# A change to a kernel

A Trainium2 kernel in raw Bass. Each change is traced through the code before it is run; then its result is given, and at the end why.

## The inputs

From the reference program:

~~~python
kernel_name = 'mk_vit_tower_d2_tok_img768_r4_172b73'
~~~

The reference program's inputs, by name, type and shape:

~~~text
x: float32 [128, 3, 64, 64]
L0_tok_ln_gamma: float32 [3840]
L0_tok_ln_beta: float32 [3840]
L0_tok_W: float32 [192, 3840]
L0_tok_b: float32 [192]
L0_attn_w_qkv: float32 [576, 192]
L0_attn_b_qkv: float32 [576]
L0_attn_w_proj: float32 [192, 192]
L0_attn_b_proj: float32 [192]
L0_ffn_gate_w: float32 [192, 4]
L0_ffn_gate_b: float32 [4]
L0_ffn_gate_center: float32 [4]
L0_ffn_w1: float32 [4, 192, 768]
L0_ffn_b1: float32 [4, 768]
L0_ffn_w2: float32 [4, 768, 192]
L0_ffn_b2: float32 [4, 192]
L1_attn_w_key: float32 [512, 192]
L1_attn_w_value: float32 [512, 192]
L1_attn_w_query: float32 [512, 192]
L1_attn_w_gate: float32 [8, 192]
L1_attn_w_out: float32 [192, 512]
L1_ffn_w_fc: float32 [192, 6144]
L1_ffn_w_proj: float32 [6144, 192]
L1_ffn_w_gate: float32 [192, 8]
~~~

## The kernel

This version passes the check below. Parts that the changes do not touch are left out, as marked.

~~~python
from contextlib import ExitStack
import concourse.bass as bass
from concourse import mybir
F32 = mybir.dt.float32
BF16 = mybir.dt.bfloat16
I32 = mybir.dt.int32
I16 = mybir.dt.int16
U32 = mybir.dt.uint32
ALU = mybir.AluOpType
ACT = mybir.ActivationFunctionType
AX = mybir.AxisListType
IMGS, CH, SIDE = 128, 3, 64
# ... lines 13 to 62 left out
def build(nc, x_strips, x_blocks, tok_w, tok_w_un, tok_gb, tok_b, consts, qkv_w, qkv_b, proj_w, proj_b,
          gate0_w, gate0_b, ffn0_a, ffn0_b, ffn0_2, ffn0_b2, lin_q, lin_kT, lin_vT, lin_oT, lin_gT,
          gate1_w, ffn1_a, ffn1_b, ffn1_2, rows0, rows1, made0, made1, out):
    with ExitStack() as ctx:
# ... lines 67 to 69 left out
        def sem(name):
            if name not in sems:
                sems[name] = ctx.enter_context(nc.semaphore(name))
            return sems[name]
# ... lines 74 to 275 left out
        def _(sp):
# ... lines 277 to 306 left out
            for c in range(2):
                sp.dma_start(wnat[0:96, 5 + c, :], proj_w[96 * c:96 * c + 96, :]).then_inc(sem("wnat_in"), 16)
            for c in range(2):
                sp.dma_start(proj_b_col[:, c:c + 1], proj_b[:, 96 * c:96 * c + 96].rearrange("o a -> a o")).then_inc(sem("bias_in"), 16)
            sp.dma_start(b1_rows[:], ffn0_b[K1:K1 + 1, :].rearrange("o (a b) -> (o a) b", b=128)).then_inc(sem("bias_in"), 16)
            sp.dma_start(gate_w0[0][:], gate0_w[0:128, :]).then_inc(sem("gate_in"), 16)
            sp.dma_start(gate_w1[0][0:K1], gate0_w[128:DIM, :]).then_inc(sem("gate_in"), 16)
            sp.dma_start(gate_b[:], gate0_w[DIM:DIM + 1, :].to_broadcast([128, E0])).then_inc(sem("gate_in"), 16)
            sp.dma_start(gate_c[:], gate0_b.to_broadcast([128, E0])).then_inc(sem("gate_in"), 16)
            sp.dma_start(gate_w0[1][:], gate1_w[0:128, :]).then_inc(sem("gate_in"), 16)
            sp.dma_start(gate_w1[1][0:K1], gate1_w[128:DIM, :]).then_inc(sem("gate_in"), 16)
            sp.wait_ge(sem("cst_in"), 32)
            sp.dma_start(made0[TOKS:TOKS + 128 * TILES0, :].rearrange("(k p) c -> p k c", p=128),
                         cst[:, C_ID:C_ID + DIM].unsqueeze(1).to_broadcast([128, TILES0, DIM])).then_inc(sem("made_set"), 16)
            sp.wait_ge(sem("pool_set"), 2)
            sp.dma_start(made1[0:2 * TOKS, :].rearrange("(k p) c -> p k c", p=128),
                         pbc[:, 0, :].unsqueeze(1).to_broadcast([128, 2 * NTOK, DIM])).then_inc(sem("made_set"), 16)
            def rows_out(F):
                for i in range(4):
                    sp.wait_ge(sem("xn_act"), 4 * (1 + F["n"]) + i + 1)
                    sp.dma_start(F["src"].rearrange("(b t) c -> b t c", t=NTOK)[:, 4 * i:4 * i + 4, :],
                                 xn[:, 4 * i:4 * i + 4, :]).then_inc(sem(f"rows_out{F['n']}"), 16)
            def weights_of(F, u, e):
                sp.dma_start(w_up[:, u, 0:HID], F["w1a"][:, bass.ds(e, HID)]).then_inc(sem(f"up_in{u}"), 16)
                for half in range(2):
                    sp.dma_start(w_up[64 * half:64 * half + 64, u, HID:UPW],
                                 F["w1b"][0:K1, bass.ds(e + half * (HID // 2), HID // 2)]).then_inc(sem(f"up_in{u}"), 16)
            def up_weights(F):
                n = F["n"]
                sp.wait_ge(sem(f"tiles_ready{n}"), 1)
                sp.wait_ge(sem(f"x_ps{n}"), 3)
                for k in range(min(F["E"], 6), F["tiles"]):
                    if k >= 6:
                        sp.wait_ge(sem(f"a_ps{n}"), 2 * (k - 5))
                    if n and k == 12:
                        late_set()
                    weights_of(F, k % 6, sp.value_load(te_i[0:1, 0, k:k + 1], min_val=0, max_val=HID * (F["E"] - 1)))
            def late_set():
                sp.wait_ge(sem("shares"), 1)
                sp.dma_start(shares[0:2 * TOKS, :].rearrange("(p k) c -> p (k c)", p=128),
                             pk[:].rearrange("p t s -> p (t s)")).then_inc(sem("shares_out"), 16)
                sp.wait_ge(sem("pool_set"), 6)
                sp.dma_start(late[0:TOKS + 128, :].rearrange("(k p) c -> p k c", p=128),
                             pbc[:, 0, :].unsqueeze(1).to_broadcast([128, NTOK + 1, DIM])).then_inc(sem("made_set"), 16)
            def outputs_in(F):
                n = F["n"]
                for u in range(3):
                    sp.wait_ge(sem(f"y_st{n}{u}"), 16 * ((F["tiles"] - LATE * n + 2 - u) // 3))
                made = F["made"][0:F["sel"] * TOKS, :].rearrange("(b r) c -> b r c", b=IMGS)
                pieces = 8 if n else 4
                per = F["sel"] * NTOK // pieces
                for i in range(pieces):
                    r = slice(per * i, per * (i + 1))
                    sp.dma_start(got[n][:, r, :], made[:, r, :]).then_inc(sem(f"back_{i}"), 16)
            sp.wait_ge(sem("wTr_ready"), 4)
            sp.dma_start(F0["w2"], ffn0_2).then_inc(sem("ffn_in0"), 16)
            sp.dma_start(b2_all, ffn0_b2.to_broadcast([128, E0 * DIM])).then_inc(sem("ffn_in0"), 16)
            sp.wait_ge(sem("o_ps"), 4)
            for k in range(E0):
                weights_of(F0, k, HID * k)
            for c in range(2):
                sp.wait_ge(sem("h_row"), c + 1)
                sp.dma_start(made0[0:TOKS, :].rearrange("(b t) c -> b t c", t=NTOK)[:, 8 * c:8 * c + 8, :],
                             h[:, 8 * c:8 * c + 8, :]).then_inc(sem("made_set"), 16)
            rows_out(F0)
            up_weights(F0)
            for dst, src in ((wqn, lin_q), (wkT0, lin_kT[0:128]), (wkT1[0:K1], lin_kT[128:DIM]), (wvT0, lin_vT[0:128]),
                             (wvT1[0:K1], lin_vT[128:DIM]), (woT, lin_oT), (wgT0, lin_gT[0:128]), (wgT1[0:K1], lin_gT[128:DIM])):
                sp.dma_start(dst, src).then_inc(sem("lin_in"), 16)
            outputs_in(F0)
            for k in range(6):
                sp.wait_ge(sem("a_ps0"), 2 * (TILES0 - (TILES0 - 1 - k) % 6))
                weights_of(F1, k, HID * k)
            for e in range(0, E1, 2):
                a, b = e * HCH * DIM, (e + 2) * HCH * DIM
                sp.dma_start(F1["w2"][:, a:b], ffn1_2[:, a:b]).then_inc(sem("ffn_in1"), 16)
            rows_out(F1)
            up_weights(F1)
            outputs_in(F1)
            for u in range(3):
# ... lines 387 to 392 stand in the diff
                sp.dma_start(out[:, a:b, :], h[:, a:b, :]).then_inc(sem("out_done"), 16)
            sp.wait_ge(sem("out_done"), 16 * len(STORES))
        @block.gpsimd
        def _(pool):
            steps = [0]
            def link(ins):
                steps[0] += 1
                ins.then_inc(sem("pool_step"), 1)
                pool.wait_ge(sem("pool_step"), steps[0])
            pool.memset(xT1[K1:128, :], 1.0).then_inc(sem("pool_set"), 1)
            pool.wait_ge(sem("pool_set"), 1)
            link(pool.memset(wnat[96:128, 5:7, :], 0.0))
            link(pool.memset(pbc[:, 0, :], 0.0))
            for w in gate_w1:
                pool.memset(w[K1:128], 0.0).then_inc(sem("pool_set"), 1)
            pool.memset(wnat[64:128, 4, :], 0.0).then_inc(sem("pool_set"), 1)
            pool.wait_ge(sem("pool_set"), 4)
            pool.wait_ge(sem("w_row"), 1)
            for n, (P, b) in enumerate(TRIPLES + [(None, 0), (None, 1)]):
                half = slice(3 * (n % 2), 3 * (n % 2) + 3)
                if n < 8:
                    k = w_chunk(P, b)
                    if n < 2:
                        link(pool.tensor_copy(sum_g[:, half], wg[:, k:k + 3, :]))
                    else:
                        link(pool.tensor_tensor(sum_g[:, half], sum_g[:, half], wg[:, k:k + 3, :], ALU.add))
                if n >= 2:
                    pool.wait_ge(sem("beta_scaled"), n + 1)
                    pool.tensor_tensor(sum_b[:, half], sum_b[:, half], prod[:, half], ALU.add).then_inc(sem("beta_added"), 1)
            pool.wait_ge(sem("beta_added"), 8)
            for s in (sum_g, sum_b):
                link(pool.tensor_tensor(s[:, 0:3, :], s[:, 0:3, :], s[:, 3:6, :], ALU.add))
                link(pool.tensor_tensor(s[:, 0, :], s[:, 0, :], s[:, 1, :], ALU.add))
                pool.tensor_tensor(s[:, 0, :], s[:, 0, :], s[:, 2, :], ALU.add).then_inc(sem("w_sums"), 1)
            pool.wait_ge(sem("o_ps"), 4)
            pool.memset(aqT1[K1:K1 + 3], 1.0).then_inc(sem("pool_set"), 1)
            def exchange(F):
                n, N = F["n"], F["tiles"]
                def load(k):
                    pool.indirect_dma_start(sx[:, k % 6], None, F["src"],
                                            bass.IndirectOffsetOnAxis(from_i[:, k:k + 1], 0)).then_inc(sem(f"sx_in{k % 6}"), 16)
                pool.wait_ge(sem(f"rows_out{n}"), 64)
                pool.wait_ge(sem("places"), 2 * n + 1)
                for k in range(10):
                    if k >= 6:
                        pool.wait_ge(sem(f"x_ps{n}"), k - 5)
                    load(k)
                pool.wait_ge(sem("places"), 2 * n + 2)
                pool.wait_ge(sem("made_set"), 64)
                for k in range(N - LATE * n):
                    pool.wait_ge(sem(f"y_out{n}"), k + 1)
                    pool.indirect_dma_start(F["made"], bass.IndirectOffsetOnAxis(to_i[:, k:k + 1], 0), yo[:, k % 3],
                                            None, compute_op=(ALU.add, ALU.bypass)[n]).then_inc(sem(f"y_st{n}{k % 3}"), 16)
                    if k + 10 < N:
                        pool.wait_ge(sem(f"x_ps{n}"), k + 5)
                        load(k + 10)
                    if n and k == 14:
                        pool.wait_ge(sem("shares_out"), 16)
                        for x in range(LATE):
                            pool.indirect_dma_start(share[:, x:x + 1], None, shares,
                                                    bass.IndirectOffsetOnAxis(to_i[:, N - LATE + x:N - LATE + x + 1], 0)
                                                    ).then_inc(sem("share_in"), 16)
            exchange(F0)
            pool.memset(pbc[:, 0, :], 0.0).then_inc(sem("pool_set"), 1)
            exchange(F1)
            pool.wait_ge(sem("made_set"), 80)
            for k in range(TILES1 - LATE, TILES1):
                pool.wait_ge(sem("y_out1"), k + 1)
                if k > TILES1 - LATE:
                    pool.wait_ge(sem(f"y_st1{(k - 1) % 3}"), 16 * ((k - 1) // 3 + 1))
                pool.indirect_dma_start(late, bass.IndirectOffsetOnAxis(late_i[:, k - TILES1 + LATE:k - TILES1 + LATE + 1], 0), yo[:, k % 3],
                                        None, compute_op=ALU.add).then_inc(sem(f"y_st1{k % 3}"), 16)
        @block.scalar
        def _(act):
            steps = [0]
            def link(ins):
                steps[0] += 1
                ins.then_inc(sem("act_step"), 1)
                act.wait_ge(sem("act_step"), steps[0])
            act.wait_ge(sem("gb_in"), 16)
# ... lines 473 to 1087 left out
        def _(dve):
# ... lines 1089 to 1521 left out
                                       by_expert(F), ALU.mult))
                link(dve.tensor_reduce(tot[:, 0:per], inc.rearrange("p (e s) -> p s e", e=E), AX.X, ALU.add))
                slot, tile, spot = (tot[:, x * per:x * per + per] for x in range(3))
                link(dve.tensor_scalar(tile, slot, 1 / 128, -0.49609375, ALU.mult, ALU.add))
                link(dve.tensor_scalar(tile, tile, ROUND, ROUND, ALU.add, ALU.subtract))
                link(dve.scalar_tensor_tensor(spot, tile, -128.0, slot, ALU.mult, ALU.add))
                hot = in_tile(F)
                wide = [128, per, N]
                dve.tensor_tensor(hot[:, :, 0, :], cst[:, C_TILE:C_TILE + N].unsqueeze(1).to_broadcast(wide),
                                  tile.unsqueeze(2).to_broadcast(wide), ALU.is_equal).then_inc(sem("hot"), 1)
                for c in range(per):
                    ins = dve.tensor_scalar(place[:, c, :], iota_bf[:], spot[:, c:c + 1], float(c + 1), ALU.is_equal, ALU.mult)
                    if c % 4 == 3:
                        ins.then_inc(sem("placed"), 1)
                tk = rt[0:1, 1280:1280 + (E - 1) * N].rearrange("p (e k) -> p e k", e=E - 1)
                link(dve.tensor_tensor(tk, cst[0:1, C_TILE:C_TILE + N].unsqueeze(1).to_broadcast([1, E - 1, N]),
                                       first[0:1, 1:E].unsqueeze(2).to_broadcast([1, E - 1, N]), ALU.is_gt))
                col, row, g = (rt[:, 256 + 40 * x:256 + 40 * x + N] for x in range(3))
                dve.wait_ge(sem("inverse_ps"), n + 1)
                link(dve.tensor_scalar(g, ps[:, 7, 0:N], 1.0, None, ALU.max))
                dve.tensor_scalar(col, ps[:, 7, 0:N], -1.0 - 0.5 * n, None, ALU.add)
                link(dve.reciprocal(g, g))
                link(dve.tensor_tensor(row, ps[:, 7, N:2 * N], g, ALU.mult))
                link(dve.scalar_tensor_tensor(row, row, float(per), col, ALU.mult, ALU.add))
                dve.tensor_scalar(from_i[:, 0:N], row, 1.0 / sel, 0.0, ALU.mult, ALU.max).then_inc(sem("places"), 1)
                link(dve.tensor_reduce(rt[0:1, 1600:1600 + N], tk.rearrange("p e k -> p k e"), AX.X, ALU.add))
                link(dve.tensor_tensor(rt[0:1, 1600:1600 + N], rt[0:1, 1600:1600 + N], own, ALU.add))
                dve.tensor_scalar(te_i[0:1, 0, 0:N], rt[0:1, 1600:1600 + N], float(HID), None, ALU.mult)
                if n == 0:
                    dve.tensor_scalar(te_i[0:1, 2, 0:N], rt[0:1, 1600:1600 + N], float(DIM), None, ALU.mult)
                    dve.tensor_scalar(te_i[0:1, 3, 0:N], rt[0:1, 1600:1600 + N], float(HCH), None, ALU.mult)
                dve.tensor_scalar(te_i[0:1, 1, 0:N], rt[0:1, 1600:1600 + N], float(HCH * DIM), None,
                                  ALU.mult).then_inc(sem(f"tiles_ready{n}"), 1)
                dump, none = rt[:, 1280:1280 + N], g
                pad = rt[:, 1324:1324 + LATE]
                link(dve.tensor_scalar(dump, cst[:, C_TILE:C_TILE + N], 128.0, cst[:, C_P + 1 + n:C_P + 2 + n], ALU.mult, ALU.add))
                link(dve.scalar_tensor_tensor(none, row, -0.75, dump, ALU.is_lt, ALU.mult))
                if n:
                    tail = slice(N - LATE, N)
                    link(dve.tensor_scalar(pad, row[:, tail], -0.75, cst[:, C_P + 1:C_P + 2], ALU.is_lt, ALU.mult))
                    dve.tensor_tensor(late_i[:], from_i[:, tail], pad, ALU.add)
                dve.scalar_tensor_tensor(to_i[:, 0:N], row, 0.5 * n, none, ALU.add, ALU.add).then_inc(sem("places"), 1)
                if n:
                    dve.wait_ge(sem("exp_out"), 2)
                    link(dve.tensor_scalar(c16, d16, 1.0, None, ALU.add))
                    link(dve.reciprocal(pk[:, :, 0], c16))
                    dve.tensor_tensor(pk[:, :, 1], d16, pk[:, :, 0], ALU.mult).then_inc(sem("shares"), 1)
            def weighted(start, end):
                for i in range(start, end):
                    dve.wait_ge(sem(f"back_{i}"), 32 if i < 4 else 16)
                    for s in range(2):
                        for t in range(2 * i, 2 * i + 2):
                            ins = dve.scalar_tensor_tensor(h[:, t, :], got[1][:, 2 * t + s, :], pk[:, t, s:s + 1], h[:, t, :], ALU.mult, ALU.add)
                        if s == 0:
                            link(ins)
                    ins.then_inc(sem("h_sum"), 1)
            def copies(F):
                n, N = F["n"], F["tiles"]
                def turned(k, u):
                    dve.wait_ge(sem(f"x_ps{n}"), k + 1)
                    at_least(dve, sem(f"a_ps{n}"), 2 * k - 10)
                    dve.tensor_copy(sT[:, u, 0:128], ps[:, 0, 0:128])
                    dve.tensor_copy(sT[0:64, u, 128:256], ps[0:64, 0, 128:256])
                    dve.tensor_copy(sT[64:128, u, 128:256], ps[0:64, 0, 128:256]).then_inc(sem(f"x_out{n}"), 1)
                def result(k, u, j):
                    if n == 0:
                        e = dve.value_load(te_i[0:1, 2, bass.ds(k, 1)], min_val=0, max_val=(E0 - 1) * DIM)
                    dve.wait_ge(sem(f"b_ps{n}"), k + 1)
                    at_least(dve, sem(f"y_st{n}{u % 3}"), 32 * j + 16 * (u // 3))
                    if n == 0:
                        ins = dve.tensor_tensor(yo[:, u % 3], ps[:, result_bank(k, N), 0:DIM], b2_all[:, bass.ds(e, DIM)], ALU.add)
                    elif isinstance(k, int) and k >= N - LATE:
                        x = k - N + LATE
                        ins = dve.tensor_scalar(yo[:, u % 3], ps[:, result_bank(k, N), 0:DIM], share[:, x:x + 1], None, ALU.mult)
                    else:
                        ins = dve.tensor_copy(yo[:, u % 3], ps[:, result_bank(k, N), 0:DIM])
                    ins.then_inc(sem(f"y_out{n}"), 1)
                def step(k, u, j):
                    for b in range(3):
                        if not isinstance(k, int) or k + 3 + b < N:
# ... lines 1602 to 1608 stand in the diff
                dve.wait_ge(sem(f"tiles_ready{n}"), 1)
                dve.wait_ge(sem(f"rows_out{n}"), 64)
                for k in range(3):
                    turned(k, k)
                triples_of(dve, N, step)
                if N % 3:
                    result(N - 1, (N - 1) % 6, (N - 1) // 6)
            layer_norms(ins)
            dve.wait_ge(sem("near_xn"), 5)
            route(F0)
            copies(F0)
            dve.wait_ge(sem("lin_in"), 128)
            dve.memset(k0bd, 0.0)
            dve.memset(v0bd, 0.0)
            dve.tensor_copy(wgx0, wgT0.unsqueeze(2).to_broadcast([128, 8, 16]))
            for w in (wkT1, wvT1, wgx1, first1):
                dve.memset(w[K1:128], 0.0)
            dve.tensor_copy(wgx1[0:K1], wgT1[0:K1].unsqueeze(2).to_broadcast([K1, 8, 16]))
            mean = ltmp[:, 16:20]
            link(dve.tensor_reduce(mean, wqn, AX.X, ALU.add))
            link(dve.tensor_scalar(mean, mean, -1 / DIM, None, ALU.mult))
            dve.tensor_tensor(wqn, wqn, mean.unsqueeze(2).to_broadcast([128, 4, DIM]), ALU.add).then_inc(sem("lin_set"), 1)
            for i in range(4):
                dve.wait_ge(sem(f"back_{i}"), 16)
                ins = ln_stats(4 * i, 4 * i + 4)
            layer_norms(ins)
            def plus_normed(start, end):
                for t in range(start, end):
                    ins = dve.tensor_scalar(h[:, t, :], h[:, t, :], stat[:, 448 + t:449 + t], stat[:, 480 + t:481 + t], ALU.mult, ALU.add)
                ins.then_inc(sem("h_plus"), 1)
            dve.wait_ge(sem("xT0_ready"), 12)
            dve.wait_ge(sem("xT1_ready"), 12)
            dve.wait_ge(sem("first_ps"), 1)
            fy, fm = ps[:, 6, 384:400], ps[:, 6, 400:416]
            dve.tensor_tensor(first0, xT0[:, 0::128], fy, ALU.mult)
            for n in range(2):
                r = slice(64 * n, 64 * n + 64)
                def odd(x):
                    return x.rearrange("p (m n j) -> p m n j", m=2, n=2)[:, :, n, :]
                ins = dve.tensor_tensor(odd(first1[0:K1]), odd(xT1[r, 0::128]), odd(fy[r]), ALU.mult)
            link(ins)
            dve.tensor_tensor(first0, first0, fm, ALU.add)
            dve.tensor_tensor(first1[0:K1], first1[0:K1], fm[0:K1], ALU.add).then_inc(sem("first_x"), 1)
            dve.wait_ge(sem("near_xn"), 6)
            plus_normed(8, 12)
            dve.wait_ge(sem("lin_set"), 1)
            for n, bd in enumerate((k0bd, v0bd)):
                dve.wait_ge(sem("lin_kv"), n + 1)
                for half in range(2):
                    r = slice(64 * half, 64 * half + 64)
                    ins = dve.tensor_copy(bd[r, :, 16 * half:16 * half + 16], ps[r, 4 + n, :].rearrange("p (c s) -> p c s", c=4)[:, :, 0:16])
                ins.then_inc(sem("lin_bd"), 1)
            dve.wait_ge(sem("lin_kv"), 3)
            link(dve.tensor_tensor(ltmp[:, 0:16], ps[:, 6, 0:16], cst[:, C_SEL:C_SEL + 16], ALU.mult))
            dve.tensor_reduce(stat[:, 500:501], ltmp[:, 0:16], AX.X, ALU.add).then_inc(sem("exp_in"), 1)
            plus_normed(12, 16)
            dve.wait_ge(sem("exp_out"), 1)
            link(dve.tensor_scalar(stat[:, 502:503], stat[:, 501:502], 1.0, None, ALU.add))
            link(dve.reciprocal(stat[:, 503:504], stat[:, 502:503]))
            dve.wait_ge(sem("lin_ab"), 2)
            link(dve.tensor_scalar(Bo, ps[:, 7, 0:DIM], stat[:, 503:504], None, ALU.mult))
            for tb in range(4):
                dve.wait_ge(sem("lin_s"), tb + 1)
                dec = cst[:, C_DEC + 4 * tb:C_DEC + 4 * tb + 4].unsqueeze(2).to_broadcast([128, 4, 128])
                dve.tensor_tensor(PT[:, 512 * tb:512 * tb + 512].rearrange("p (t b) -> p t b", t=4),
                                  ps[:, 2 + tb, :].rearrange("p (t b) -> p t b", t=4), dec, ALU.mult).then_inc(sem("lin_p"), 1)
            dve.wait_ge(sem("h_plus"), 3)
            for b in range(8):
                dve.wait_ge(sem("lin_o"), b + 1)
                for t in range(2 * b, 2 * b + 2):
                    ins = dve.scalar_tensor_tensor(h[:, t, :], lin_ps(t), stat[:, 464 + t:465 + t], h[:, t, :], ALU.mult, ALU.add)
                ins.then_inc(sem("h_row"), 1)
                if b:
                    dve.wait_ge(sem("h_row"), 2 + b)
                    ln_stats(2 * b - 2, 2 * b)
            dve.wait_ge(sem("h_row"), 10)
            layer_norms(ln_stats(14, 16))
# ... lines 1686 to 1692 stand in the diff
                r = slice(4 * i, 4 * i + 4)
                dve.tensor_tensor(h[:, r, :], h[:, r, :], got_late[:, r, :], ALU.add).then_inc(sem("h_final"), 1)
def constants():
    import numpy as np
    c = np.zeros((128, C_END), np.float32)
    p = np.arange(128)
    c[:, C_ID:C_ID + 128] = np.eye(128)
    c[:, C_TRI:C_TRI + 128] = p[:, None] < p[None, :]
    c[:, C_ONE:C_ONE + 128] = 1
    c[:, C_PA] = p // 16 % 2 == 0
    c[:, C_PB] = p // 16 % 2 == 1
    c[:, C_KE] = (p // 16 % 2 == 0) * HD ** -0.5
    c[:, C_KO] = (p // 16 % 2 == 1) * HD ** -0.5
    s, t = p[:, None] % NTOK, np.arange(NTOK)[None, :]
    c[:, C_DEC:C_DEC + NTOK] = np.where(s < t, 0.1 * 0.95 ** np.maximum(t - 1 - s, 0), 0)
    c[:, C_SEL:C_SEL + NTOK] = s == t
    c[:, C_IOTA:C_IOTA + 8] = np.arange(8)
    c[:, C_TILE:C_TILE + 40] = np.arange(40)
    c[:, C_P] = p
    c[:, C_P + 1] = TOKS + 1 + p
    c[:, C_P + 2] = 2 * TOKS + 1 + p
    c[:, C_IOTA128:C_IOTA128 + 128] = p[None, :]
    seg = np.ones((E0 * 16 + E1 * 32,))
    seg[0:E0 * 16:16] = 0
    seg[E0 * 16::32] = 0
    c[:, C_SEG:] = seg
    return c
def lay_out(inputs):
    import numpy as np
    a = {k: np.asarray(v) for k, v in inputs.items()}
    x = a["x"].reshape(IMGS, CH, NB, BLK, NB, BLK)
    rolled = np.roll(x, 1, axis=2).reshape(IMGS, CH, 4, 2, BLK, NB, BLK)
    d = {"x_strips": rolled.transpose(3, 4, 6, 2, 5, 1, 0).reshape(128, 4, NB, CH * IMGS),
         "x_blocks": x.transpose(0, 2, 4, 1, 3, 5).reshape(IMGS, NB * NB, BFEAT)}
    def tok(w):
        n = w.shape[0]
        w = w.reshape(n, 2, BLK, 2, BLK, 5, CH)
        sh = np.empty((128, 2, 4, CH, n), w.dtype)
        un = np.empty((128, 2, CH, n), w.dtype)
        for P in range(2):
            for b in range(-1, 3):
                g = {(0, 0): 1, (1, 1): 2, (0, 1): 3, (1, 0): 4}[P, int(b >= 1)]
                sh[:, P, b + 1] = w[:, :, :, (b + 1) % 2, :, g, :].transpose(1, 2, 3, 4, 0).reshape(128, CH, n)
        for b in range(2):
            un[:, b] = w[:, ::-1, :, b, :, 0, :].transpose(1, 2, 3, 4, 0).reshape(128, CH, n)
        return sh.reshape(128, NCHUNK, n), un.reshape(128, 6, n)
    d["tok_w"], d["tok_w_un"] = tok(a["L0_tok_W"])
    gs, gu = tok(a["L0_tok_ln_gamma"][None])
    bs, bu = tok(a["L0_tok_ln_beta"][None])
    d["tok_gb"] = np.concatenate([gs[..., 0], gu[..., 0], bs[..., 0], bu[..., 0]], 1)
    d["tok_b"] = a["L0_tok_b"][None]
    d["consts"] = constants()
    d["qkv_w"], d["qkv_b"] = a["L0_attn_w_qkv"], a["L0_attn_b_qkv"][None]
    d["proj_w"], d["proj_b"] = a["L0_attn_w_proj"], a["L0_attn_b_proj"][None]
    def chunked(w):
        return w.reshape(-1, 128, w.shape[-1]).transpose(1, 0, 2)
    d["gate0_w"] = np.concatenate([a["L0_ffn_gate_w"], a["L0_ffn_gate_b"][None]])
    d["gate0_b"] = a["L0_ffn_gate_center"][None]
    up = a["L0_ffn_w1"].transpose(1, 0, 2).reshape(DIM, E0 * HID)
    d["ffn0_a"], d["ffn0_b"] = up[:128], np.concatenate([up[128:], a["L0_ffn_b1"].reshape(1, -1)])
    d["ffn0_2"] = a["L0_ffn_w2"].reshape(E0, HCH, 128, DIM).transpose(2, 0, 1, 3).reshape(128, -1)
    d["ffn0_b2"] = a["L0_ffn_b2"].reshape(1, -1)
    d["lin_q"] = chunked(a["L1_attn_w_query"])
    d["lin_kT"], d["lin_vT"] = a["L1_attn_w_key"].T, a["L1_attn_w_value"].T
    d["lin_oT"] = chunked(a["L1_attn_w_out"].T)
    d["lin_gT"] = a["L1_attn_w_gate"].T
    d["gate1_w"] = a["L1_ffn_w_gate"]
    up = a["L1_ffn_w_fc"].reshape(DIM, HID, E1).transpose(0, 2, 1).reshape(DIM, E1 * HID)
    d["ffn1_a"], d["ffn1_b"] = up[:128], up[128:]
    d["ffn1_2"] = a["L1_ffn_w_proj"].reshape(HCH, 128, DIM, E1).transpose(1, 3, 0, 2).reshape(128, -1)
    return {k: np.ascontiguousarray(v) for k, v in d.items()}
def kernel(**inputs):
    import concourse.bacc as _bacc
    from concourse.bass_utils import run_bass_kernel_spmd as _run
    nc = _bacc.Bacc("TRN2", target_bir_lowering=False, num_devices=1)
    arrays = lay_out(inputs)
    args = {n: nc.dram_tensor(n, a.shape, F32, kind="ExternalInput").ap() for n, a in arrays.items()}
    args["out"] = nc.dram_tensor("out", (IMGS, NTOK, DIM), F32, kind="ExternalOutput").ap()
    for n, tiles in enumerate((TILES0, TILES1)):
        args[f"rows{n}"] = nc.dram_tensor(f"rows{n}", (TOKS, DIM), F32).ap()
# ... lines 1773 to 1776 left out
~~~

## The check

Each version is built for the chip and then run in the instruction-level simulator with its race detector on. The run must end, and the outputs must be finite and agree with the reference within bounds. A version can fail by a data race, a semaphore race, a deadlock, NaN or inf, wrong values, a read of memory that it has not written, or a refusal by the build. The simulator fills memory that was never written with NaN and refuses most reads of bytes that still belong to an earlier tile.

## Change 1, to the kernel above

~~~diff
--- before.py
+++ after.py
@@ -387,6 +387,7 @@
                 sp.wait_ge(sem(f"y_st1{u}"), 16 * ((TILES1 + 2 - u) // 3))
             for i in range(4):
                 r = slice(4 * i, 4 * i + 4)
+                sp.wait_ge(sem("h_sum"), i + 1)
                 sp.dma_start(got_late[:, r, :], late[0:TOKS, :].rearrange("(b t) c -> b t c", t=NTOK)[:, r, :]).then_inc(sem(f"back_{i}"), 16)
             for i, (a, b) in enumerate(STORES):
                 sp.wait_ge(sem("h_final"), i + 1)
@@ -1602,7 +1603,7 @@
                             turned(k + 3 + b, (u + 3 + b) % 6)
                         if n and isinstance(k, int) and k + 3 == N:
                             dve.wait_ge(sem("share_in"), 16 * LATE)
-                            weighted(*((0, 0), (0, 2), (2, 5))[b])
+                            weighted(0, (0, 0, 1)[b])
                         result(k + b, u + b, j)
                 if n == 0:
                     dve.wait_ge(sem("ffn_in0"), 32)
@@ -1686,7 +1687,7 @@
             dve.wait_ge(sem("near_xn"), 7)
             route(F1)
             copies(F1)
-            weighted(5, 8)
+            weighted(1, 8)
             dve.wait_ge(sem("h_sum"), 8)
             for i in range(4):
                 dve.wait_ge(sem(f"back_{i}"), 48)
~~~

### Trace

1. The diff, hunk by hunk.
 - Hunk 1, SP queue: a new `sp.wait_ge(sem("h_sum"), i + 1)` before each of the four `got_late` loads (`late` DRAM to `got_late[:, 4i:4i+4]`, `back_i` += 16).
 - Hunk 2, DVE, last triple of `copies(F1)`: `weighted` ranges (0,0),(0,2),(2,5) become (0,0),(0,0),(0,1). Touches `h`, `got[1]`, `pk`, `back_i`, `h_sum`.
 - Hunk 3, DVE after `copies(F1)`: `weighted(5, 8)` becomes `weighted(1, 8)`.

2. Coverage of pieces. Old: 0-1, 2-4, 5-7. New: 0, then 1-7. Each piece i runs once, handling t = 2i, 2i+1 and `got[1][:, 4i:4i+4]`. `ins.then_inc(sem("h_sum"), 1)` fires eight times in ascending order, so `dve.wait_ge(sem("h_sum"), 8)` is still met. `weighted(0, 0)` has an empty loop, and its `ins.then_inc` lies inside the loop, so no unbound name arises.

3. `back_i` counts. `outputs_in(F0)` with `pieces = 4` gives 16 on `back_0..3`; the DVE waits for 16 there before its layer norm. `outputs_in(F1)` with 8 pieces brings `back_0..3` to 32 and `back_4..7` to 16. The `got_late` loads bring `back_0..3` to 48.
 Question: can `weighted(1)`, waiting for `back_1 >= 32`, be satisfied by a mixture of the F1 piece and the late piece? It now sits after the last `result`, so all of `y_st1` can complete and SP can reach the late loop early. The Trainium skill's DMA page warns of just this: two in-flight DMAs on one semaphore can fill a count before either has landed.
 For i = 1, SP needs `h_sum >= 2`, which only the end of `weighted(1)` gives, after its wait on `back_1 >= 32`. For i = 3, SP needs 4, after `weighted(3)` passed `back_3 >= 32`. For i = 0, `weighted(0)` has passed. The added line closes the question for all four.

4. Deadlock question: SP now waits on DVE while DVE waits on SP. DVE chain: `weighted(1)` needs `back_1 >= 32`, supplied by `outputs_in(F1)`, issued earlier on SP. Pieces 2 to 7 likewise. No piece needs a `got_late` load. The first wait on such a load is `dve.wait_ge(sem(f"back_{i}"), 48)`, after `h_sum` reaches 8. SP's four waits therefore all clear.
 Before that, `outputs_in(F1)` waits for the first TILES1 - LATE stores, which come from earlier results; the last triple adds no need for them to be later. The late loop's `y_st1` totals need the last result, preceded now only by `weighted(0)`. No cycle.

5. Earlier results in the last triple: the second result no longer waits behind `weighted(0, 2)`. Does a late store then disturb SP's `y_st1` wait in `outputs_in(F1)`? Each result first does `at_least(dve, sem(f"y_st{n}{u % 3}"), 32 * j + 16 * (u // 3))`, the total of all earlier stores on that yo slot. So that slot's later increment is issued only after the lower total is reached, and the value SP wants is not made up of partial DMAs. The late stores also go to `late`, not to `made1`, so SP's read of `made` is not touched. The `share_in` wait stays ahead of all three results.

6. Memory. Declarations of `got`, `got_late` and `h` are left out. If `got_late` shared bytes with the front of `got[1]`, load i would overwrite columns 4i to 4i+3 only after `weighted(i)` had read them, since `h_sum >= i+1` follows the s = 1 operations; the queue is strict FIFO on VectorE and the increment rides on the last instruction. If it is separate, nothing is at stake. Pieces 5 to 7 were already read after the last `result`, so `got[1]` and `pk` outlive that point; an overlap of pieces 1 to 4 with anything else cannot be settled from printed lines, and none is indicated.

7. Same-engine hazards inside `weighted`: s = 0 writes `h[:, t]`, `link(ins)` waits for it, then s = 1 reads it. Unchanged. Neighbouring pieces touch different t. Final adds on `h` follow `h_sum >= 8`, and stores follow `h_final`. No operand shape or engine changes.

8. Does `h_sum` have other incrementers? In printed lines only `weighted` increments it, in DVE order, so SP's thresholds have one meaning. Unseen scalar lines are not guessed at.

9. Weighing: same arithmetic, later placement, no cycle. The riskiest access is `weighted(1..3)` against the `got_late` loads sharing `back_1..3`, closed by `sp.wait_ge(sem("h_sum"), i + 1)`. The forecast is that the version passes.

Verdict before the run: it passes the check (chance of passing: 92 in 100).

### Result

The version passed the check. It also gave the right result on a Trainium2 chip.

## Why change 1 passed

A near version failed with a semaphore race:

~~~text
SemaphoreRace: SP (I-1137) increments semaphore 141:back_1 from 32 to 48 and is not ordered after DVE (I-8894)'s wait for it >= 32, which can be met by SP (I-1126) (incremented it to 32) and also by this update: on hardware the wait may pass after either.
~~~

From that version to this one:

~~~diff
--- before.py
+++ after.py
@@ -388,4 +388,5 @@
             for i in range(4):
                 r = slice(4 * i, 4 * i + 4)
+                sp.wait_ge(sem("h_sum"), i + 1)
                 sp.dma_start(got_late[:, r, :], late[0:TOKS, :].rearrange("(b t) c -> b t c", t=NTOK)[:, r, :]).then_inc(sem(f"back_{i}"), 16)
             for i, (a, b) in enumerate(STORES):
~~~

The change moves `weighted` pieces 1 to 4 from ahead of the last expert results to after `copies(F1)`. For `back_1..3`, DVE waits for 32, which the `outputs_in(F1)` load supplies, and the later `got_late` load adds 16 more to the same semaphore.

In the original kernel pieces 0 to 4 ran before the last `result`. SP reached the late loads only after all `y_st1` totals, which need that result's store, so DVE's waits came first. Piece 0 keeps that chain; pieces 1 to 3 lose it.

The added `sp.wait_ge(sem("h_sum"), i + 1)` replaces it. `weighted(i)` raises `h_sum` to i + 1 only after its `back_i` wait, so the raise to 48 follows the wait for 32. No cycle results: no piece needs a late load.

The near version lacked this line. Its message names `back_1`, the first piece that lost the old order: I-1137 takes it from 32 to 48, unordered after I-8894's wait for 32, which I-1126 should meet.

The message supplies the deciding rule: a wait must not be satisfiable by a later increment that is ordered neither after the wait nor after the increments the wait counts. The DMA page supplies the reason: engine completions of two DMAs in flight can mix in one count.

The trace in hindsight. The forecast was right. Step 3 decided it: it asked whether a mixture of the F1 and late loads could meet `back_1 >= 32`, and closed that with the added wait for i = 0 to 3. The near version's message confirms the danger for `back_1`.

Steps 3 and 4 also named the link that the old order used: with `weighted(1)` after the last `result`, all of `y_st1` can complete first, and the late loop's totals need that result. Steps 6 and 8 rested partly on left-out declarations and scalar lines. The clean simulator run and the right result on the chip show no fault from them in those runs.

To carry over. When a DMA wait is moved later past the work that held back the next DMA on the same semaphore, check that the issuer still waits for something the waiting engine signals after that wait, or for the increments that the wait counts.
